# A change to a kernel

A Trainium2 kernel in raw Bass. Each change is traced through the code before it is run; then its result is given, and at the end why.

## The inputs

From the reference program:

~~~python
kernel_name = 'mk_prb_d1_jaxref_r8_a50ee6'
~~~

The reference program's inputs, by name, type and shape:

~~~text
L0_attn_x: float32 [4, 512, 128]
L0_attn_ln1_g: float32 [128]
L0_attn_ln1_b: float32 [128]
L0_attn_ln2_g: float32 [128]
L0_attn_ln2_b: float32 [128]
L0_attn_W_qkv: float32 [128, 384]
L0_attn_W_O: float32 [128, 128]
L0_attn_b_O: float32 [128]
L0_attn_W_ug: float32 [128, 256]
L0_attn_b_ug: float32 [256]
L0_attn_B_w: float32 [128, 128]
L0_attn_A: float32 [128]
L0_attn_C_w: float32 [128, 128]
L0_attn_mlp_W1: float32 [128, 512]
L0_attn_mlp_b1: float32 [512]
L0_attn_mlp_W2: float32 [512, 128]
L0_attn_mlp_b2: float32 [128]
L0_ffn_router_ln_w: float32 [128]
L0_ffn_router_ln_b: float32 [128]
L0_ffn_router_w: float32 [128, 8]
L0_ffn_router_b: float32 [8]
L0_ffn_exp_ln_w: float32 [8, 128]
L0_ffn_exp_ln_b: float32 [8, 128]
L0_ffn_w1: float32 [8, 128, 512]
L0_ffn_b1: float32 [8, 512]
L0_ffn_w2: float32 [8, 512, 128]
L0_ffn_b2: float32 [8, 128]
L0_ffn_out_ln_w: float32 [128]
L0_ffn_out_ln_b: float32 [128]
~~~

## The kernel

This version passes the check below. Parts that the changes do not touch are left out, as marked.

~~~python
from contextlib import ExitStack
import numpy as np
import concourse.bass as bass
from concourse import mybir
ALU = mybir.AluOpType
ACT = mybir.ActivationFunctionType
F32 = mybir.dt.float32
BF16 = mybir.dt.bfloat16
I32 = mybir.dt.int32
U32 = mybir.dt.uint32
AX_X = mybir.AxisListType.X
P = 128
D = 128
NB, SEQ = 4, 512
T = NB * SEQ // P
TB = SEQ // P
H, DH = 16, 8
HG = 4
W = 32
NBLK = SEQ // W
NCH = NBLK // 2
E, FF, K = 8, 512, 2
FC = FF // P
NT = (NB * SEQ * K) // P + E - 1
MB = NB * SEQ // P
EPS = 1e-5
NEG = -1e30
C_ID = 0
C_TRI = C_ID + P
C_HEAD = C_TRI + P
C_BLK = C_HEAD + H
C_MASK = C_BLK + W
C_RESET = C_MASK + 4 * W
C_IE = C_RESET + E * T
C_J = C_IE + E
C_TI = C_J + MB
C_SEL = C_TI + NT
C_ONE = C_SEL + 1
C_ID0 = C_ONE + E
C_PAD = C_ID0 + K * T
C_N = C_PAD + NT
V_G1, V_B1, V_G2, V_B2, V_BU, V_A, V_RW, V_RB = range(8)
V_M1 = 8
V_N = V_M1 + FC
K_W1 = 0
K_W2 = K_W1 + FF
K_EW = K_W2 + FC * D
K_EB = K_EW + 1
K_B1 = K_EB + 1
K_B2 = K_B1 + FC
K_N = K_B2 + D
R_G, R_O, R_M2, R_OB = 0, D, 2 * D, 3 * D
R_N = 4 * D
QR = 32
RP = 3 * QR
RING = 6
STEPS = 12
LEAD = 9
DR = D + 1
MAGIC = 0x5F3759DF
# ... lines 61 to 82 left out
def program(nc, x_d, const_d, vec_d, row_d, wqkv_d, wo_d, wug_d, bw_d, cw_d, m1_d, m2_d,
            rw_d, rb_d, pk_d, ow_d, out_d):
    xs_d = nc.dram_tensor("sorted_rows", (NT * P, DR), F32).ap()
    es_d = nc.dram_tensor("expert_rows", ((K * T + NT) * P, D), F32).ap()
    mm = nc.tensor.matmul
    ctx = ExitStack()
    with ctx:
        def sb(name, shape, dt=F32):
            return ctx.enter_context(nc.sbuf_tensor(name, shape, dt))
        def bank(name):
            return ctx.enter_context(nc.psum_tensor(name, [P, 512], F32))
        def sem(name):
            return ctx.enter_context(nc.semaphore(name))
        const = sb("const", [P, C_N])
        vec = sb("vec", [P, V_N])
        rowp = sb("rowp", [RP, R_N], BF16)
        sel0 = sb("sel0", [RP, P], BF16)
        wqkv = sb("wqkv", [P, 3 * D])
        wo = sb("wo", [P, D])
        wug = sb("wug", [P, 2 * D])
        bw = sb("bw", [P, D])
        cw = sb("cw", [P, D])
        m1 = sb("m1", [P, FF])
        m2 = sb("m2", [P, FC, D])
        rw = sb("rw", [P, E])
        rb = sb("rb", [P, E])
        ow = sb("ow", [P, D])
        wdrive = sb("wdrive", [P, D])
        wv = sb("wv", [P, D])
        identb = sb("identb", [P, P], BF16)
        maskb = sb("maskb", [P, 4 * W], BF16)
        ones = sb("ones", [P, P])
        half = sb("half", [P, T // 2])
        ident = const[:, C_ID:C_ID + P]
        x = sb("x", [P, T, D])
        xn = sb("xn", [P, T, D])
        xrow = sb("xrow", [P, T, DR])
        xhat = xrow[:, :, 0:D]
        xn1T = sb("xn1T", [P, T * P])
        acc = xhat
        st = sb("st", [P, T, 6])
# ... lines 124 to 132 left out
        xa = sb("xa", [P, SEQ])
# ... lines 134 to 137 left out
        vT = sb("vT", [P, SEQ])
# ... lines 139 to 144 left out
        xrT = pr
# ... lines 146 to 151 left out
        spare = sb("spare", [P, 1])
        st2 = sb("st2", [P, TB, 6])
        ln2 = sb("ln2", [P, 8, TB])
        hh = sb("hh", [P, SEQ])
        hT = sb("hT", [P, SEQ])
        gT = sb("gT", [P, FC, SEQ])
        rowf = sc[0:RP, 0, 0:R_N]
        ET = E * T
        early = gT[:, :, :].rearrange("p c n -> p (c n)")
        logit = early[:, 0:ET].rearrange("p (t e) -> p t e", e=E)
        top = early[:, ET:2 * ET].rearrange("p (t e) -> p t e", e=8)
        topi = early[:, 2 * ET:3 * ET].bitcast(U32).rearrange("p (t e) -> p t e", e=8)
        pick = early[:, 3 * ET:5 * ET].rearrange("p (k e t) -> p k e t", k=K, e=E)
        picks, tot, incl, base = (early[:, n * ET:(n + 1) * ET] for n in range(5, 9))
        slotf = early[:, 9 * ET:11 * ET].rearrange("p (k e t) -> p k e t", k=K, e=E)
        cmpj = early[:, 11 * ET:11 * ET + E * MB].rearrange("p (e j) -> p e j", e=E)
        xg = sb("xg", [P, RING, DR])
        ids = sb("ids", [P, RING], I32)
        pk = sb("pk", [P, RING * K_N])
        xeT = sb("xeT", [P, 2, P])
        heT = sb("heT", [P, 2, FF])
        eo = sb("eo", [P, RING, D])
        rowsk = pk[:, 0:K * T * D].rearrange("p (k t d) -> p k t d", k=K, t=T)
        comb = sb("comb", [P, T, D])
        padding = pk[:, 0:NT * DR].rearrange("p (n d) -> p n d", d=DR)
        st3 = sb("st3", [P, T // 2, 6])
        ln3 = sb("ln3", [P, 4, T // 2])
        rstd3 = sb("rstd3", [P, T])
        nmr3 = sb("nmr3", [P, T // 2])
        GA, GB, GC = bank("GA"), bank("GB"), bank("GC")
        S = [bank("S0"), bank("S1")]
        OV, XT, EO = bank("OV"), bank("XT"), bank("EO")
        XT4 = [GA, GB, S[0], S[1]]
        x_in = [sem(f"x_in{b}") for b in range(NB)]
        w_in = sem("w_in")
        wm_in = sem("wm_in")
        wo_in = sem("wo_in")
        xs_zero = sem("xs_zero")
        zero_set = sem("zero_set")
        pool_ids = sem("pool_ids")
        row_ids = sem("row_ids")
        scattered = [sem("scattered0"), sem("scattered1")]
        row_in = [sem(f"row_in{n}") for n in range(RING)]
        pk_in = [sem(f"pk_in{n}") for n in range(RING)]
        row_out = [sem(f"row_out{n}") for n in range(RING)]
        gathered = [sem(f"gathered{b}") for b in range(NB)]
        texp_ready = sem("texp_ready")
        stored = sem("stored")
        pool_const = sem("pool_const")
        xa_ready = sem("xa_ready")
        dve = sem("dve_chain")
        comb_chain = sem("comb_chain")
        dve_setup = sem("dve_setup")
        xh_ready = sem("xh_ready")
        pe_xT = sem("pe_xT")
        act_xT = sem("act_xT")
        act_xn = sem("act_xn")
        nmr_ready = sem("nmr_ready")
        norm1 = sem("norm1")
        act_weigh = sem("act_weigh")
        act_warm = sem("act_warm")
        act_norm3 = sem("act_norm3")
        nmr3_ready = sem("nmr3_ready")
        pool_w3 = sem("pool_w3")
        gates = sem("gates")
# ... lines 217 to 237 left out
        def tok3(ap):
            return ap.rearrange("p (t d) -> p t d", d=D)
        def chain(eng, count):
            def link(ins):
                count[0] += 1
                ins.then_inc(dve, 1)
                eng.wait_ge(dve, count[0])
            return link
        def after(t, k):
            return t[0], t[1] + k
        def tile(t):
            return t[0] * RING + t[1]
        def turn_of(t):
            return t[0] + t[1] // RING
        def exists(t):
            return not isinstance(t[0], int) or 0 <= tile(t) < NT
        def need(eng, semaphore, value):
            if not isinstance(value, int) or value > 0:
                eng.wait_ge(semaphore, value)
        def spread(b):
            heads = [(m, g) for m in range(4) for g in range(HG)]
            n = 6 if isinstance(b, int) and b == 0 else 10
            return heads[:n], heads[n:]
        def sequences(eng, attend, step, start=lambda n: None, end=lambda n: None, unroll=False):
            first = LEAD - 2
            drain = NT - first - (NB - 2) * STEPS
            def lead(n):
                start(n)
                late = n - (STEPS - 2)
                if late >= 0:
                    for s in range(late, late + 1 if n < STEPS - 1 else LEAD):
                        step((0, s - 2))
            attend(0, lead)
            if unroll:
                for b in range(1, NB - 1):
                    attend(b, lambda n: step((0, (b - 1) * STEPS + first + n)))
            else:
                with eng.Fori(1, NB - 1) as b:
                    attend(b, lambda n: step(((b - 1) * (STEPS // RING), first + n)))
            def last(n):
                if n < drain:
                    step((0, NT - drain + n))
                end(n)
            attend(NB - 1, last)
        @block.sync
        def _(sp):
            for b in range(NB):
                sp.dma_start(x[:, b * TB:(b + 1) * TB, :], x_d[b].rearrange("(t p) d -> p t d", p=P)
                             ).then_inc(x_in[b], 16)
            for dst, src in ((const[:, :], const_d), (vec[:, :], vec_d), (rw[:, :], rw_d),
                             (rb[:, :], rb_d.unsqueeze(0).to_broadcast([P, E]))):
                sp.dma_start(dst, src).then_inc(w_in, 16)
            for dst, src in ((wqkv[:, :], wqkv_d), (wug[:, :], wug_d), (bw[:, :], bw_d), (rowf, row_d)):
                sp.dma_start(dst, src).then_inc(wm_in, 16)
            for dst, src in ((wo[:, :], wo_d), (cw[:, :], cw_d), (m1[:, :], m1_d),
                             (m2[:, :, :], m2_d.rearrange("(c p) d -> p c d", p=P)),
                             (ow[:, :], ow_d.unsqueeze(0).to_broadcast([P, D]))):
                sp.dma_start(dst, src).then_inc(wo_in, 16)
            sp.wait_ge(zero_set, 2)
            sp.dma_start(xs_d.rearrange("(n p) d -> p n d", p=P), padding).then_inc(xs_zero, 16)
            def load_packet(t):
                u = t[1] % RING
                need(sp, dve_eo, tile(t) - RING + 1)
                e = sp.value_load(texp[0:1, bass.ds(tile(t), 1)], min_val=0, max_val=E - 1)
                sp.dma_start(pk[:, u * K_N:(u + 1) * K_N], pk_d[bass.ds(e, 1)].rearrange("a p n -> p (a n)")
                             ).then_inc(pk_in[u], 16)
            def load_rows(t):
                u = t[1] % RING
                need(sp, pe_xeT, tile(t) - RING + 1)
                need(sp, pool_ids, tile(t) - RING + 1)
                sp.dma_start(xg[:, u, :], xs_d[bass.ds(tile(t) * P, P), :]).then_inc(row_in[u], 16)
            sp.wait_ge(xs_zero, 16)
            sp.wait_ge(texp_ready, 1)
            for n in range(RING):
                load_packet((0, n))
            for h in range(2):
                sp.wait_ge(scattered[h], 16 * K * T // 2)
            for n in range(RING):
                load_rows((0, n))
            quads = (NT - RING) // RING
            with sp.Fori(0, quads) as j:
                for u in range(RING):
                    load_rows((j, u + RING))
                    load_packet((j, u + RING))
            for n in range((quads + 1) * RING, NT):
                load_rows((0, n))
                load_packet((0, n))
            for u in range(RING):
                sp.wait_ge(row_out[u], 16 * ((NT - 1 - u) // RING + 1))
            for b in range(NB):
                for k in range(K):
                    sp.dma_start(rowsk[:, k, b * TB:(b + 1) * TB, :],
                                 es_d[bass.ds((k * T + b * TB) * P, TB * P), :].rearrange(
                                     "(t p) d -> p t d", p=P)).then_inc(gathered[b], 16)
            def put(tiles):
                sp.dma_start(out_d.rearrange("b (t p) d -> p (b t) d", p=P)[:, tiles, :], comb[:, tiles, :]
                             ).then_inc(stored, 16)
            for b in range(2, NB):
                sp.wait_ge(out_ready, b - 1)
                put(slice(b * TB, b * TB + TB))
            sp.wait_ge(out0_ready, 1)
            put(slice(0, T // 2))
            sp.wait_ge(stored, 16 * (NB - 1))
        @block.gpsimd
        def _(pool):
            pool.memset(half[:, :], -0.5).then_inc(pool_const, 1)
            pool.memset(ones[:, :], 1.0).then_inc(pool_const, 1)
            pool.memset(kx[:, :, :, 0:W], 0.0).then_inc(pool_const, 1)
            pool.wait_ge(pool_const, 3)
            pool.memset(padding[:, :, 0:D], 0.0).then_inc(zero_set, 1)
            pool.wait_ge(w_in, 64)
            pool.tensor_copy(padding[:, :, D:DR].rearrange("p n d -> p (n d)").bitcast(I32),
                             const[:, C_PAD:C_PAD + NT]).then_inc(zero_set, 1)
            for k in range(K):
                for h in range(2):
                    first = h * T // 2
                    if k:
                        pool.wait_ge(scattered[h], 16 * T // 2)
                    pool.tensor_copy(xrow[:, first:first + T // 2, D:DR].rearrange("p t d -> p (t d)").bitcast(I32),
                                     const[:, C_ID0 + k * T + first:C_ID0 + k * T + first + T // 2]
                                     ).then_inc(row_ids, 1)
                    pool.wait_ge(row_ids, 2 * k + h + 1)
                    if k == 0 and h == 0:
                        pool.wait_ge(slots_ready, 1)
                        pool.wait_ge(xs_zero, 16)
                        pool.wait_ge(xh_ready, NB)
                    for t in range(first, first + T // 2):
                        pool.indirect_dma_start(xs_d, bass.IndirectOffsetOnAxis(ap=sloti[:, k, t:t + 1], axis=0),
                                                xrow[:, t, :], None).then_inc(scattered[h], 16)
            def attend(b, beside):
                for n in range(6):
                    beside(n)
                pool.wait_ge(var_ready, b + 1)
                pool.tensor_tensor(ln2[:, 4, :], ln2[:, 3, :], half[:, 0:TB], ALU.pow).then_inc(rstd_ready, 1)
                for n in range(6, STEPS):
                    beside(n)
            def take_ids(t):
                u = t[1] % RING
                pool.wait_ge(row_in[u], 16 * turn_of(t) + 16)
                need(pool, row_out[u], 16 * turn_of(t))
                pool.tensor_copy(ids[:, u:u + 1], xg[:, u, D:DR].bitcast(I32)).then_inc(pool_ids, 1)
            def scatter(t):
                u = t[1] % RING
                pool.wait_ge(dve_eo, tile(t) + 1)
                pool.wait_ge(pool_ids, tile(t) + 1)
                pool.indirect_dma_start(es_d, bass.IndirectOffsetOnAxis(ap=ids[:, u:u + 1], axis=0),
                                        eo[:, u, :], None).then_inc(row_out[u], 16)
            def step(t):
                for part, k in ((take_ids, 2), (scatter, 0)):
                    if exists(after(t, k)):
                        part(after(t, k))
            sequences(pool, attend, step, unroll=True)
            def norm3(h):
                pool.wait_ge(var3_ready, h + 1)
                pool.tensor_tensor(rstd3[:, h * T // 2:(h + 1) * T // 2], ln3[:, 3, :], half[:, :], ALU.pow
                                   ).then_inc(rstd3_ready, 1)
            norm3(0)
            pool.wait_ge(rstd3_ready, 1)
            pool.tensor_tensor(nmr3[:, :], ln3[:, 0, :], rstd3[:, 0:T // 2], ALU.mult).then_inc(nmr3_ready, 1)
            norm3(1)
            pool.wait_ge(act_norm3, 1)
            pool.tensor_tensor(comb[:, 0:T // 2, :], comb[:, 0:T // 2, :],
                               ow[:, :].unsqueeze(1).to_broadcast([P, T // 2, D]), ALU.mult).then_inc(pool_w3, 1)
        @block.scalar
        def _(act):
            def norm(tiles):
                for t in tiles:
                    ins = act.activation(xn[:, t, :], x[:, t, :], ACT.Identity, scale=lnt[:, 5, t:t + 1],
                                         bias=lnt[:, 10, t:t + 1])
                ins.then_inc(norm1, 1)
            act.wait_ge(nmr_ready, 1)
            norm(range(T // 4))
            act.wait_ge(w_in, 64)
            for b in range(NB):
                act.wait_ge(pe_xT, b + 1)
                if b >= 2:
                    act.wait_ge(pe_logit, b - 1)
                act.activation(xrT[:, b % 2, :], XT4[b][:, :], ACT.Identity,
                               scale=vec[:, V_RW:V_RW + 1], bias=vec[:, V_RB:V_RB + 1]).then_inc(act_xT, 1)
                act.activation(xa[:, :] if b == 0 else xn1T[:, b * SEQ:(b + 1) * SEQ], XT4[b][:, :], ACT.Identity,
                               scale=vec[:, V_G1:V_G1 + 1], bias=vec[:, V_B1:V_B1 + 1]
                               ).then_inc(xa_ready if b == 0 else act_xn, 1)
            norm(range(T // 4, T))
            def start(n):
                if n == 1:
                    act.wait_ge(diff_ready, 1)
                    act.activation(gw[:, 2, :], gw[:, 3, :], ACT.Exp).then_inc(diff_exp, 1)
            def warm(function, n):
                need(act, act_warm, n)
                act.activation(spare[:, :], const[:, C_ONE:C_ONE + 1], function).then_inc(act_warm, 1)
            act.sem_inc(act_gelu, FC)
            act.sem_inc(act_y, 1)
            act.wait_ge(pool_const, 3)
            def attend(b, beside):
                act.wait_ge(pe_q, b + 1)
                act.activation(qT[:, :], GA[:, :], ACT.Identity, scale=float(DH) ** -0.5).then_inc(act_q, 1)
                act.wait_ge(pe_k, b + 1)
                act.wait_ge(dve_kx, b + 1)
                need(act, act_kx, b)
                act.activation(kT[:, :], GB[:, :], ACT.Identity).then_inc(act_k, 1)
                beside(0)
                act.wait_ge(pe_drive, b + 1)
                act.wait_ge(dve_scan, b + 1)
                act.activation(drive[:, :], GC[:, :], ACT.Identity, bias=vec[:, V_BU:V_BU + 1]).then_inc(act_drive, 1)
                act.wait_ge(act_k, b + 1)
                act.wait_ge(pe_scores, NCH * b + NCH)
# ... lines 444 to 450 left out
                act.wait_ge(pe_gate, b + 2)
                act.activation(gate[:, :], GB[:, :], ACT.Tanh, scale=0.5).then_inc(act_gate, 1)
                beside(2)
                beside(3)
# ... lines 455 to 459 left out
                act.wait_ge(pe_y, b + 1)
                act.activation(yS[:, :], GA[:, :], ACT.Identity).then_inc(act_y, 1)
                warm(ACT.Gelu, 2 * b + 1)
                for n in range(4, 9):
                    beside(n)
                act.wait_ge(pe_hT, b + 1)
                act.activation(hT[:, :], GB[:, :], ACT.Identity, scale=vec[:, V_G2:V_G2 + 1],
                               bias=vec[:, V_B2:V_B2 + 1]).then_inc(act_hT, 1)
                beside(9)
                act.wait_ge(pe_mlp2, b + 1)
                for c in range(FC):
                    act.wait_ge(pe_mlp1, FC * b + c + 1)
                    act.activation(gT[:, c, :], [GA, GB, GC, GA][c][:, :], ACT.Gelu,
                                   bias=vec[:, V_M1 + c:V_M1 + c + 1]).then_inc(act_gelu, 1)
                for n in range(10, STEPS):
                    beside(n)
            def gelu(t):
                u, i = t[1] % 2, tile(t)
                act.wait_ge(pe_he, i + 1)
                need(act, pe_eo, i - 1)
                b1 = (t[1] % RING) * K_N + K_B1
                for c in range(FC):
                    ins = act.activation(heT[:, u, c * P:(c + 1) * P], S[u][:, c * P:(c + 1) * P], ACT.Gelu,
                                         bias=pk[:, b1 + c:b1 + c + 1])
                ins.then_inc(act_he, 1)
            def rows_T(t):
                i, u, w = tile(t), t[1] % 2, (t[1] % RING) * K_N
                act.wait_ge(pe_xeT, i + 1)
                act.wait_ge(pk_in[t[1] % RING], 16 * turn_of(t) + 16)
                need(act, pe_he, i - 1)
                act.activation(xeT[:, u, :], XT[:, 0:P], ACT.Identity, scale=pk[:, w + K_EW:w + K_EW + 1],
                               bias=pk[:, w + K_EB:w + K_EB + 1]).then_inc(act_xeT, 1)
            def step(t):
                for part, k in ((rows_T, 2), (gelu, 1)):
                    if exists(after(t, k)):
                        part(after(t, k))
            sequences(act, attend, step, start=start)
            act.wait_ge(gates, 3)
            for b in range(NB // 2, NB):
                act.wait_ge(gathered[b], 16 * K)
                for t in range(b * TB, (b + 1) * TB):
                    act.activation(comb[:, t, :], rowsk[:, 0, t, :], ACT.Identity, scale=gw[:, 0, t:t + 1])
                    ins = act.activation(rowsk[:, 1, t, :], rowsk[:, 1, t, :], ACT.Identity, scale=gw[:, 1, t:t + 1])
            ins.then_inc(act_weigh, 1)
            act.wait_ge(nmr3_ready, 1)
            for t in range(T // 2):
                ins = act.activation(comb[:, t, :], comb[:, t, :], ACT.Identity, scale=rstd3[:, t:t + 1],
                                     bias=nmr3[:, t:t + 1])
            ins.then_inc(act_norm3, 1)
        @block.tensor
        def _(pe):
            pe.wait_ge(w_in, 64)
            def turn(b):
                pe.wait_ge(xh_ready, b + 1)
                for t in range(TB):
                    last = nc.tensor.transpose(XT4[b][:, t * P:(t + 1) * P],
                                               xhat[:, b * TB + t, :], ident)
                last.then_inc(pe_xT, 1)
            def route(b):
                pe.wait_ge(act_xT, b + 1)
                for t in range(TB):
                    n = b * TB + t
                    last = mm(GC[:, n * E:(n + 1) * E], xrT[:, b % 2, t * P:(t + 1) * P], rw[:, :],
                              start=True, stop=True)
                last.then_inc(pe_logit, 1)
            turn(0)
            for b in range(NB):
                if b + 1 < NB:
                    turn(b + 1)
                route(b)
            def start(n):
                if n == 0:
                    pe.wait_ge(picks_ready, 1)
                    pe.wait_ge(pool_const, 3)
                    mm(XT[:, 0:ET], const[:, C_TRI:C_TRI + P], picks, start=True, stop=True)
                    mm(EO[:, 0:ET], ones[:, :], picks, start=True, stop=True).then_inc(pe_rank, 1)
            pe.sem_inc(pe_scores, NCH)
            pe.sem_inc(pe_gate, 1)
            pe.sem_inc(pe_pv, 1)
            pe.sem_inc(pe_mlp2, 1)
            pe.wait_ge(dve_setup, 7)
            pe.wait_ge(act_xn, 1)
            pe.wait_ge(logit_read, 1)
            def bias_row(out, at):
                mm(out, sel0[:, :], rowp[:, at:at + D].unsqueeze(1).to_broadcast([RP, TB, D]),
                   start=True, stop=False, skip_group_check=True)
            def sums(out, h):
                q, k = slice(h * SEQ // 2, (h + 1) * SEQ // 2), slice(h * NBLK // 2, (h + 1) * NBLK // 2)
                for s in range(2):
                    for g in range(HG):
                        last = mm(out[g * W:(g + 1) * W, q], const[:, C_BLK:C_BLK + W], pT[:, k, g, s, :],
                                  start=(s == 0), stop=(s == 1), skip_group_check=True)
                last.then_inc(pe_den, 1)
            def per_tile(out, lhs, rhs, h=None):
                for t in range(TB) if h is None else range(h * TB // 2, (h + 1) * TB // 2):
                    last = mm(out[:, t * P:(t + 1) * P], lhs[:, t * P:(t + 1) * P], rhs, start=False,
                              stop=(t == TB - 1), skip_group_check=True)
                return last
            def pv(kb, first):
                n = 2 if kb + 1 < NBLK else 1
                lo = pT[:, kb, 0, 1, :]
                for g in range(HG):
                    rhs = bass.AP(lo.tensor, lo.offset + g * 2 * W, [list(lo.ap[0]), [HG * 2 * W - W, n], [1, W]])
                    last = mm(OV[g * W:(g + 1) * W, kb * W:(kb + n) * W], vx[:, kb, g * W:(g + 1) * W], rhs,
                              start=first, stop=(kb == NBLK - 1), skip_group_check=True)
                return last
            def attend(b, beside):
                pe.wait_ge(xa_ready, b + 1)
                pe.wait_ge(act_gelu, FC * b + 4)
                mm(GA[:, :], wqkv[:, 0:D], xa[:, :], start=True, stop=True).then_inc(pe_q, 1)
                mm(GB[:, :], wqkv[:, D:2 * D], xa[:, :], start=True, stop=True).then_inc(pe_k, 1)
                beside(0)
                mm(GC[:, :], wdrive[:, :], xa[:, :], start=True, stop=True).then_inc(pe_drive, 1)
                pe.wait_ge(act_q, b + 1)
                mm(GA[:, :], wv[:, :], xa[:, :], start=True, stop=True).then_inc(pe_v, 1)
                pe.wait_ge(act_k, b + 1)
                bias_row(GB[:, :], R_G)
                per_tile(GB, xa, wug[:, D:2 * D]).then_inc(pe_gate, 1)
                for n in range(1, 4):
                    beside(n)
                pe.wait_ge(dve_kx, b + 2)
                pe.wait_ge(act_kx, b + 1)
                if isinstance(b, int) and b == 0:
                    pe.wait_ge(act_xn, NB - 1)
                    pe.wait_ge(wo_in, 16 * 5)
                else:
                    pe.wait_ge(act_he, min(NT, (b - 1) * STEPS + LEAD - 2 + 5) if isinstance(b, int) else
                               (b - 1) * STEPS + LEAD - 2 + 5)
                for c in range(NCH + 3):
                    if c < NCH:
# ... lines 590 to 593 left out
                        for k in range(2):
                            j = 2 * c + k
                            for m in range(4):
                                last = mm(S[c % 2][m * W:(m + 1) * W, k * 256:(k + 1) * 256],
                                          qT[:, j * W:(j + 1) * W], kx[:, m, :, j * W:(j + 2) * W],
                                          start=False, stop=(k == 1), skip_group_check=True)
                        last.then_inc(pe_scores, 1)
                    if c == 3:
                        pe.wait_ge(dve_scan, b + 2)
                        pe.wait_ge(dve_vx, b + 1)
                        for t in range(TB):
                            last = mm(GA[:, t * P:(t + 1) * P], states[:, t * P:(t + 1) * P], cw[:, :],
                                      start=True, stop=True)
                        last.then_inc(pe_y, 1)
                        pe.wait_ge(dve_acc, b + 1)
                    if c >= 3:
# ... lines 610 to 617 left out
                last = pv(NBLK - 1, False)
                last.then_inc(pe_pv, 1)
                pe.wait_ge(act_gate, b + 1)
                sums(GB, 1)
# ... lines 622 to 625 left out
                for h in range(2):
                    pe.wait_ge(dve_oT, 2 * b + h + 1)
                    last = per_tile(GC, oT, wo[:, :], h)
                last.then_inc(pe_attn, 1)
                for n in range(5, 9):
                    beside(n)
                pe.wait_ge(dve_h, b + 1)
                for t in range(TB):
                    last = nc.tensor.transpose(GB[:, t * P:(t + 1) * P], hh[:, t * P:(t + 1) * P], ident)
                last.then_inc(pe_hT, 1)
                beside(9)
                pe.wait_ge(act_hT, b + 1)
# ... lines 638 to 648 left out
                for c in range(FC):
                    pe.wait_ge(act_gelu, FC * b + c + 5)
                    for t in range(TB):
                        last = mm(OV[:, t * P:(t + 1) * P], gT[:, c, t * P:(t + 1) * P], m2[:, c, :],
                                  start=False, stop=(c == FC - 1), skip_group_check=True)
                last.then_inc(pe_mlp2, 1)
                for n in range(11, STEPS):
                    beside(n)
            def rows_T(t):
                i, u = tile(t), t[1] % RING
                pe.wait_ge(row_in[u], 16 * turn_of(t) + 16)
                need(pe, act_xeT, i)
                nc.tensor.transpose(XT[:, 0:P], xg[:, u, 0:D], ident).then_inc(pe_xeT, 1)
            def layer1(t):
                i, u, w = tile(t), t[1] % 2, (t[1] % RING) * K_N + K_W1
                pe.wait_ge(act_xeT, i + 1)
                pe.wait_ge(pk_in[t[1] % RING], 16 * turn_of(t) + 16)
                need(pe, act_he, i - 1)
                for c in range(FC):
                    last = mm(S[u][:, c * P:(c + 1) * P], pk[:, w + c * P:w + (c + 1) * P], xeT[:, u, :],
                              start=True, stop=True)
                last.then_inc(pe_he, 1)
            def layer2(t):
                i, u, w = tile(t), t[1] % 2, (t[1] % RING) * K_N + K_W2
                pe.wait_ge(act_he, i + 1)
                need(pe, dve_eo, i)
                for c in range(FC):
                    last = mm(EO[:, 0:P], heT[:, u, c * P:(c + 1) * P], pk[:, w + c * P:w + (c + 1) * P],
                              start=(c == 0), stop=(c == FC - 1))
                last.then_inc(pe_eo, 1)
            def step(t):
                for part, k in ((rows_T, 2), (layer1, 1), (layer2, 0)):
                    if exists(after(t, k)):
                        part(after(t, k))
            sequences(pe, attend, step, start=start)
        @block.vector
        def _(v):
# ... lines 686 to 688 left out
            def moments(stats, out, done=dve):
                me, ve, mo, vo = (stats[:, :, n] for n in (1, 2, 4, 5))
                tt(out[:, 0, :], me, mo, ALU.add).then_inc(done, 1)
                tt(out[:, 1, :], me, mo, ALU.subtract).then_inc(done, 1)
                tt(out[:, 2, :], ve, vo, ALU.add).then_inc(done, 1)
                return 3
# ... lines 695 to 705 left out
            v.wait_ge(dve, count[0])
            ts(lnt[:, 0, :], lnt[:, 0, :], 0.5, None, ALU.mult).then_inc(dve, 1)
            count[0] += 1
            link(tt(lnt[:, 1, :], lnt[:, 1, :], lnt[:, 1, :], ALU.mult))
# ... lines 710 to 718 left out
                link(tt(w, y, y, ALU.mult))
                link(stt(w, w, -0.5, a, ALU.mult, ALU.mult))
                link(stt(y, w, 1.5, y, ALU.add, ALU.mult))
            tt(lnt[:, 7, :], lnt[:, 5, :], lnt[:, 6, :], ALU.mult).then_inc(dve, 1)
            count[0] += 1
            stt(lnt[:, 10, :], lnt[:, 0, :], -1.0, lnt[:, 5, :], ALU.mult, ALU.mult).then_inc(nmr_ready, 1)
            v.wait_ge(dve, count[0])
            for b in range(NB):
                for t in range(TB * b, TB * b + TB):
                    ins = ts(xhat[:, t, :], x[:, t, :], lnt[:, 0, t:t + 1], lnt[:, 7, t:t + 1], ALU.subtract, ALU.mult)
                ins.then_inc(xh_ready, 1)
            v.wait_ge(w_in, 64)
            v.wait_ge(wm_in, 64)
            tt(wdrive[:, :], bw[:, :], wug[:, 0:D], ALU.add).then_inc(dve_setup, 1)
            v.tensor_copy(wv[:, :].rearrange("p (m g d) -> p m g d", m=4, g=HG),
                          wqkv[:, 2 * D:3 * D].rearrange("p (g m d) -> p m g d", g=HG, m=4)).then_inc(dve_setup, 1)
            v.tensor_copy(identb[:, :], ident).then_inc(dve_setup, 1)
            v.tensor_copy(maskb[:, :], const[:, C_MASK:C_MASK + 4 * W]).then_inc(dve_setup, 1)
            link(tt(rowf[:, R_M2:R_M2 + D], rowf[:, R_M2:R_M2 + D], rowf[:, R_OB:R_OB + D], ALU.add))
            link(v.tensor_copy(rowp[:, :], rowf))
            link(tt(rowf, rowf, rowp[:, :], ALU.subtract))
            v.tensor_copy(rowp[QR:2 * QR, :], rowf[QR:2 * QR]).then_inc(dve_setup, 1)
            link(v.tensor_copy(rowp[2 * QR:RP, :], rowf[2 * QR:RP]))
            link(tt(rowf[2 * QR:RP], rowf[2 * QR:RP], rowp[2 * QR:RP, :], ALU.subtract))
            v.tensor_copy(rowp[2 * QR:RP, :], rowf[2 * QR:RP]).then_inc(dve_setup, 1)
            v.wait_ge(pool_const, 3)
            ts(sel0[:, :], ones[0:RP, :], const[0:RP, C_SEL:C_SEL + 1], None, ALU.mult).then_inc(dve_setup, 1)
            v.wait_ge(pe_logit, NB)
            link(tt(logit[:, :, :], GC[:, 0:T * E].rearrange("p (t e) -> p t e", e=E),
                    rb[:, :].unsqueeze(1).to_broadcast([P, T, E]), ALU.add))
            v.sem_inc(logit_read, 1)
            for t in range(T):
                ins = v.max(top[:, t, :], logit[:, t, :])
            link(ins)
            for t in range(T):
                ins = v.max_index(topi[:, t, :], top[:, t, :], logit[:, t, :])
            link(ins)
            link(v.tensor_copy(topf[:, :, :].rearrange("p k t -> p t k"), topi[:, :, 0:K]))
            for k in range(K):
                ins = tt(pick[:, k, :, :], topf[:, k, :].unsqueeze(1).to_broadcast([P, E, T]),
                         const[:, C_IE:C_IE + E].unsqueeze(2).to_broadcast([P, E, T]), ALU.is_equal)
            link(ins)
            tt(picks[:, :].rearrange("p (e t) -> p e t", e=E), pick[:, 0, :, :], pick[:, 1, :, :], ALU.add
               ).then_inc(picks_ready, 1)
            tt(gw[:, 3, :], top[:, :, 1], top[:, :, 0], ALU.subtract).then_inc(diff_ready, 1)
            v.wait_ge(pe_rank, 1)
            link(v.tensor_copy(tot[:, :], EO[:, 0:E * T]))
# ... lines 766 to 789 left out
            def start(n):
                if n == 4:
                    v.wait_ge(diff_exp, 1)
                    ts(gw[:, 3, :], gw[:, 2, :], 1.0, None, ALU.add).then_inc(gates, 1)
                    v.wait_ge(gates, 1)
                    v.reciprocal(gw[:, 0, :], gw[:, 3, :]).then_inc(gates, 1)
                    v.wait_ge(gates, 2)
                    tt(gw[:, 1, :], gw[:, 2, :], gw[:, 0, :], ALU.mult).then_inc(gates, 1)
            CH = 12
            k0 = count[0]
            def attend(b, beside):
                n = [0]
                def link1(ins):
                    n[0] += 1
                    ins.then_inc(dve, 1)
                    v.wait_ge(dve, b * CH + k0 + n[0])
# ... lines 806 to 818 left out
                tt(vx[:, :, :].rearrange("p k (g m d) -> p (k g) m d", g=HG, m=4),
                   vT[:, :].rearrange("p (n d) -> p n d", d=DH).unsqueeze(2).to_broadcast([P, NBLK * HG, 4, DH]),
                   const[:, C_BLK:C_BLK + W].rearrange("p (m d) -> p m d", m=4).unsqueeze(1).to_broadcast(
                       [P, NBLK * HG, 4, DH]), ALU.mult).then_inc(dve_vx, 1)
                beside(3)
                v.wait_ge(act_drive, b + 1)
# ... lines 825 to 839 left out
                        v.wait_ge(act_exp, NCH * b + i + 1)
                        v.transpose(pT[:, 2 * i:2 * i + 2, :, :, :].rearrange("p a g s q -> p (a g s q)"),
                                    pr[:, i % 2, :]).then_inc(dve_pT, 1)
                for h in range(2):
                    q = slice(h * SEQ // 2, (h + 1) * SEQ // 2)
                    v.wait_ge(pe_den, 2 * b + h + 1)
                    v.reciprocal(rden[:, q], [GC, GB][h][:, q]).then_inc(dve_rden, 1)
                    v.wait_ge(dve_rden, 2 * b + h + 1)
                    v.wait_ge(pe_pv, b + 2)
                    tt(oT[:, q], OV[:, q], rden[:, q], ALU.mult).then_inc(dve_oT, 1)
                beside(4)
                v.wait_ge(act_y, b + 2)
                v.wait_ge(norm1, 2)
                link1(tt(mix[:, 0, :], yS[:, :], xn[:, bass.ds(b * TB, TB), :].rearrange("p t d -> p (t d)"), ALU.add))
                v.wait_ge(pe_attn, b + 1)
                tt(mix[:, 1, :], GC[:, :], yS[:, :], ALU.subtract).then_inc(dve_attn, 1)
                v.wait_ge(dve_attn, b + 1)
                v.wait_ge(act_gate, b + 1)
                link1(stt(mix[:, 2, :], gate[:, :], 1.0, mix[:, 1, :], ALU.add, ALU.mult))
                link1(stt(x2[:, :], mix[:, 2, :], 0.5, mix[:, 0, :], ALU.mult, ALU.add))
                beside(5)
                for t in range(TB):
                    ins = v.bn_stats(st2[:, t, :], x2[:, t * D:(t + 1) * D])
                link1(ins)
                n[0] += moments(st2, ln2)
# ... lines 865 to 867 left out
                link1(stt(ln2[:, 2, :], ln2[:, 1, :], D / 4, ln2[:, 2, :], ALU.mult, ALU.add))
                ts(ln2[:, 3, :], ln2[:, 2, :], 1.0 / D, EPS, ALU.mult, ALU.add).then_inc(var_ready, 1)
                if not (isinstance(b, int) and b == NB - 1):
                    v.wait_ge(pe_gate, b + 2)
                    v.tensor_copy(xa[:, :], xn1T[:, bass.ds((b + 1) * SEQ, SEQ)]).then_inc(xa_ready, 1)
                beside(6)
                v.wait_ge(rstd_ready, b + 1)
# ... lines 875 to 890 left out
            def finish(t):
                i, u, w = tile(t), t[1] % RING, (t[1] % RING) * K_N + K_B2
                v.wait_ge(pe_eo, i + 1)
                need(v, row_out[u], 16 * turn_of(t))
                tt(eo[:, u, :], EO[:, 0:P], pk[:, w:w + D], ALU.add).then_inc(dve_eo, 1)
            def step(t):
                if exists(t):
                    finish(t)
            HT2 = T // 2
            def combine(h):
                n = [h * 9]
                tiles = range(h * HT2, (h + 1) * HT2)
                def link3(ins):
                    n[0] += 1
                    ins.then_inc(comb_chain, 1)
                    v.wait_ge(comb_chain, n[0])
                if h == 0:
                    for t in tiles:
                        v.wait_ge(gathered[t // TB], 16 * K)
                        ins = ts(comb[:, t, :], rowsk[:, 0, t, :], gw[:, 0, t:t + 1], None, ALU.mult)
                    link3(ins)
# ... lines 912 to 927 left out
                link3(stt(ln3[:, 2, :], ln3[:, 1, :], D / 4, ln3[:, 2, :], ALU.mult, ALU.add))
                ts(ln3[:, 3, :], ln3[:, 2, :], 1.0 / D, EPS, ALU.mult, ALU.add).then_inc(var3_ready, 1)
                return n[0]
            sequences(v, attend, step, start=start, end=lambda n: combine(0) if n == 10 else None)
# ... lines 932 to 944 left out
def kernel(**inputs):
# ... lines 946 to 948 left out
    def at(n):
        return a["L0_attn_" + n]
    def ft(n):
        return a["L0_ffn_" + n]
    bug = at("b_ug")
    vec = np.concatenate(
        [np.stack([at("ln1_g"), at("ln1_b"), at("ln2_g"), at("ln2_b"), bug[:D], at("A"), ft("router_ln_w"),
                   ft("router_ln_b")]), at("mlp_b1").reshape(FC, P)]).T
# ... lines 957 to 970 left out
    args = [nc.dram_tensor(f"in_{n}", v.shape, mybir.dt.from_np(v.dtype), kind="ExternalInput").ap()
            for n, v in arrays.items()]
    out = nc.dram_tensor("out_0", (NB, SEQ, D), F32, kind="ExternalOutput").ap()
# ... lines 974 to 977 left out
~~~

## The check

Each version is built for the chip and then run in the instruction-level simulator with its race detector on. The run must end, and the outputs must be finite and agree with the reference within bounds. A version can fail by a data race, a semaphore race, a deadlock, NaN or inf, wrong values, a read of memory that it has not written, or a refusal by the build. The simulator fills memory that was never written with NaN and refuses most reads of bytes that still belong to an earlier tile.

## Change 1, to the kernel above

~~~diff
--- before.py
+++ after.py
@@ -104,7 +104,7 @@
         cw = sb("cw", [P, D])
         m1 = sb("m1", [P, FF])
         m2 = sb("m2", [P, FC, D])
-        rw = sb("rw", [P, E])
+        rw = sb("rw", [P, W])
         rb = sb("rb", [P, E])
         ow = sb("ow", [P, D])
         wdrive = sb("wdrive", [P, D])
@@ -164,6 +164,7 @@
         pick = early[:, 3 * ET:5 * ET].rearrange("p (k e t) -> p k e t", k=K, e=E)
         picks, tot, incl, base = (early[:, n * ET:(n + 1) * ET] for n in range(5, 9))
         slotf = early[:, 9 * ET:11 * ET].rearrange("p (k e t) -> p k e t", k=K, e=E)
+        logitq = vT[:, :]
         cmpj = early[:, 11 * ET:11 * ET + E * MB].rearrange("p (e j) -> p e j", e=E)
         xg = sb("xg", [P, RING, DR])
         ids = sb("ids", [P, RING], I32)
@@ -188,6 +189,7 @@
         wo_in = sem("wo_in")
         xs_zero = sem("xs_zero")
         zero_set = sem("zero_set")
+        rw_set = sem("rw_set")
         pool_ids = sem("pool_ids")
         row_ids = sem("row_ids")
         scattered = [sem("scattered0"), sem("scattered1")]
@@ -201,7 +203,7 @@
         xa_ready = sem("xa_ready")
         dve = sem("dve_chain")
         comb_chain = sem("comb_chain")
-        dve_setup = sem("dve_setup")
+        pool_setup = sem("pool_setup")
         xh_ready = sem("xh_ready")
         pe_xT = sem("pe_xT")
         act_xT = sem("act_xT")
@@ -256,7 +258,7 @@
                 eng.wait_ge(semaphore, value)
         def spread(b):
             heads = [(m, g) for m in range(4) for g in range(HG)]
-            n = 6 if isinstance(b, int) and b == 0 else 10
+            n = 4 if isinstance(b, int) and b == 0 else 10
             return heads[:n], heads[n:]
         def sequences(eng, attend, step, start=lambda n: None, end=lambda n: None, unroll=False):
             first = LEAD - 2
@@ -284,7 +286,7 @@
             for b in range(NB):
                 sp.dma_start(x[:, b * TB:(b + 1) * TB, :], x_d[b].rearrange("(t p) d -> p t d", p=P)
                              ).then_inc(x_in[b], 16)
-            for dst, src in ((const[:, :], const_d), (vec[:, :], vec_d), (rw[:, :], rw_d),
+            for dst, src in ((const[:, :], const_d), (vec[:, :], vec_d), (rw[:, 0:E], rw_d),
                              (rb[:, :], rb_d.unsqueeze(0).to_broadcast([P, E]))):
                 sp.dma_start(dst, src).then_inc(w_in, 16)
             for dst, src in ((wqkv[:, :], wqkv_d), (wug[:, :], wug_d), (bw[:, :], bw_d), (rowf, row_d)):
@@ -340,6 +342,7 @@
             sp.wait_ge(stored, 16 * (NB - 1))
         @block.gpsimd
         def _(pool):
+            pool.memset(rw[:, E:W], 0.0).then_inc(rw_set, 1)
             pool.memset(half[:, :], -0.5).then_inc(pool_const, 1)
             pool.memset(ones[:, :], 1.0).then_inc(pool_const, 1)
             pool.memset(kx[:, :, :, 0:W], 0.0).then_inc(pool_const, 1)
@@ -348,6 +351,30 @@
             pool.wait_ge(w_in, 64)
             pool.tensor_copy(padding[:, :, D:DR].rearrange("p n d -> p (n d)").bitcast(I32),
                              const[:, C_PAD:C_PAD + NT]).then_inc(zero_set, 1)
+            pool.wait_ge(wm_in, 64)
+            pool.tensor_tensor(wdrive[:, :], bw[:, :], wug[:, 0:D], ALU.add).then_inc(pool_setup, 1)
+            pool.tensor_copy(wv[:, :].rearrange("p (m g d) -> p m g d", m=4, g=HG),
+                             wqkv[:, 2 * D:3 * D].rearrange("p (g m d) -> p m g d", g=HG, m=4)
+                             ).then_inc(pool_setup, 1)
+            pool.tensor_copy(identb[:, :], ident).then_inc(pool_setup, 1)
+            pool.tensor_copy(maskb[:, :], const[:, C_MASK:C_MASK + 4 * W]).then_inc(pool_setup, 1)
+            pool.tensor_tensor(sel0[:, :], ones[0:RP, :], const[0:RP, C_SEL:C_SEL + 1].to_broadcast([RP, P]),
+                               ALU.mult).then_inc(pool_setup, 1)
+            pool.tensor_tensor(rowf[:, R_M2:R_M2 + D], rowf[:, R_M2:R_M2 + D], rowf[:, R_OB:R_OB + D], ALU.add
+                               ).then_inc(pool_setup, 1)
+            pool.wait_ge(pool_setup, 6)
+            pool.tensor_copy(rowp[:, :], rowf).then_inc(pool_setup, 1)
+            pool.wait_ge(pool_setup, 7)
+            pool.tensor_tensor(rowf, rowf, rowp[:, :], ALU.subtract).then_inc(pool_setup, 1)
+            pool.wait_ge(pool_setup, 8)
+            pool.tensor_copy(rowp[QR:2 * QR, :], rowf[QR:2 * QR]).then_inc(pool_setup, 1)
+            pool.wait_ge(pool_setup, 9)
+            pool.tensor_copy(rowp[2 * QR:RP, :], rowf[2 * QR:RP]).then_inc(pool_setup, 1)
+            pool.wait_ge(pool_setup, 10)
+            pool.tensor_tensor(rowf[2 * QR:RP], rowf[2 * QR:RP], rowp[2 * QR:RP, :], ALU.subtract
+                               ).then_inc(pool_setup, 1)
+            pool.wait_ge(pool_setup, 11)
+            pool.tensor_copy(rowp[2 * QR:RP, :], rowf[2 * QR:RP]).then_inc(pool_setup, 1)
             for k in range(K):
                 for h in range(2):
                     first = h * T // 2
@@ -408,17 +435,23 @@
             act.wait_ge(nmr_ready, 1)
             norm(range(T // 4))
             act.wait_ge(w_in, 64)
+            def first_norm(b):
+                act.activation(xa[:, :] if b == 0 else xn1T[:, b * SEQ:(b + 1) * SEQ], XT4[b][:, :], ACT.Identity,
+                               scale=vec[:, V_G1:V_G1 + 1], bias=vec[:, V_B1:V_B1 + 1]
+                               ).then_inc(xa_ready if b == 0 else act_xn, 1)
             for b in range(NB):
                 act.wait_ge(pe_xT, b + 1)
                 if b >= 2:
                     act.wait_ge(pe_logit, b - 1)
                 act.activation(xrT[:, b % 2, :], XT4[b][:, :], ACT.Identity,
                                scale=vec[:, V_RW:V_RW + 1], bias=vec[:, V_RB:V_RB + 1]).then_inc(act_xT, 1)
-                act.activation(xa[:, :] if b == 0 else xn1T[:, b * SEQ:(b + 1) * SEQ], XT4[b][:, :], ACT.Identity,
-                               scale=vec[:, V_G1:V_G1 + 1], bias=vec[:, V_B1:V_B1 + 1]
-                               ).then_inc(xa_ready if b == 0 else act_xn, 1)
-            norm(range(T // 4, T))
+                if b == 0:
+                    first_norm(0)
+            for b in range(1, NB):
+                first_norm(b)
             def start(n):
+                if n == 2:
+                    norm(range(T // 4, T))
                 if n == 1:
                     act.wait_ge(diff_ready, 1)
                     act.activation(gw[:, 2, :], gw[:, 3, :], ACT.Exp).then_inc(diff_exp, 1)
@@ -509,6 +542,7 @@
         @block.tensor
         def _(pe):
             pe.wait_ge(w_in, 64)
+            pe.wait_ge(rw_set, 1)
             def turn(b):
                 pe.wait_ge(xh_ready, b + 1)
                 for t in range(TB):
@@ -517,9 +551,9 @@
                 last.then_inc(pe_xT, 1)
             def route(b):
                 pe.wait_ge(act_xT, b + 1)
-                for t in range(TB):
-                    n = b * TB + t
-                    last = mm(GC[:, n * E:(n + 1) * E], xrT[:, b % 2, t * P:(t + 1) * P], rw[:, :],
+                for q in range(4):
+                    last = mm(GC[q * W:(q + 1) * W, b * P:(b + 1) * P], rw[:, :],
+                              xrT[:, b % 2, :].rearrange("p (t q j) -> p t q j", q=4, j=W)[:, :, q, :],
                               start=True, stop=True)
                 last.then_inc(pe_logit, 1)
             turn(0)
@@ -537,7 +571,7 @@
             pe.sem_inc(pe_gate, 1)
             pe.sem_inc(pe_pv, 1)
             pe.sem_inc(pe_mlp2, 1)
-            pe.wait_ge(dve_setup, 7)
+            pe.wait_ge(pool_setup, 5)
             pe.wait_ge(act_xn, 1)
             pe.wait_ge(logit_read, 1)
             def bias_row(out, at):
@@ -573,6 +607,7 @@
                 pe.wait_ge(act_q, b + 1)
                 mm(GA[:, :], wv[:, :], xa[:, :], start=True, stop=True).then_inc(pe_v, 1)
                 pe.wait_ge(act_k, b + 1)
+                pe.wait_ge(pool_setup, 12)
                 bias_row(GB[:, :], R_G)
                 per_tile(GB, xa, wug[:, D:2 * D]).then_inc(pe_gate, 1)
                 for n in range(1, 4):
@@ -728,23 +763,9 @@
                     ins = ts(xhat[:, t, :], x[:, t, :], lnt[:, 0, t:t + 1], lnt[:, 7, t:t + 1], ALU.subtract, ALU.mult)
                 ins.then_inc(xh_ready, 1)
             v.wait_ge(w_in, 64)
-            v.wait_ge(wm_in, 64)
-            tt(wdrive[:, :], bw[:, :], wug[:, 0:D], ALU.add).then_inc(dve_setup, 1)
-            v.tensor_copy(wv[:, :].rearrange("p (m g d) -> p m g d", m=4, g=HG),
-                          wqkv[:, 2 * D:3 * D].rearrange("p (g m d) -> p m g d", g=HG, m=4)).then_inc(dve_setup, 1)
-            v.tensor_copy(identb[:, :], ident).then_inc(dve_setup, 1)
-            v.tensor_copy(maskb[:, :], const[:, C_MASK:C_MASK + 4 * W]).then_inc(dve_setup, 1)
-            link(tt(rowf[:, R_M2:R_M2 + D], rowf[:, R_M2:R_M2 + D], rowf[:, R_OB:R_OB + D], ALU.add))
-            link(v.tensor_copy(rowp[:, :], rowf))
-            link(tt(rowf, rowf, rowp[:, :], ALU.subtract))
-            v.tensor_copy(rowp[QR:2 * QR, :], rowf[QR:2 * QR]).then_inc(dve_setup, 1)
-            link(v.tensor_copy(rowp[2 * QR:RP, :], rowf[2 * QR:RP]))
-            link(tt(rowf[2 * QR:RP], rowf[2 * QR:RP], rowp[2 * QR:RP, :], ALU.subtract))
-            v.tensor_copy(rowp[2 * QR:RP, :], rowf[2 * QR:RP]).then_inc(dve_setup, 1)
-            v.wait_ge(pool_const, 3)
-            ts(sel0[:, :], ones[0:RP, :], const[0:RP, C_SEL:C_SEL + 1], None, ALU.mult).then_inc(dve_setup, 1)
             v.wait_ge(pe_logit, NB)
-            link(tt(logit[:, :, :], GC[:, 0:T * E].rearrange("p (t e) -> p t e", e=E),
+            link(v.transpose(logitq, GC[:, :]))
+            link(tt(logit[:, :, :], logitq.rearrange("p (t e) -> p t e", e=W)[:, :, 0:E],
                     rb[:, :].unsqueeze(1).to_broadcast([P, T, E]), ALU.add))
             v.sem_inc(logit_read, 1)
             for t in range(T):
~~~

### Trace

1. The diff, hunk by hunk.
- `rw` grows from [P, E] to [P, W], 8 to 32 columns.
- `logitq` is a new name for `vT[:, :]`, [128, 512].
- New semaphore `rw_set`; `dve_setup` becomes `pool_setup`.
- `spread(0)` splits the heads 4/12 instead of 6/10.
- The `rw` load targets `rw[:, 0:E]`, on `w_in`.
- GpSimd zeroes `rw[:, E:W]` and increments `rw_set`.
- The setup of `wdrive`, `wv`, `identb`, `maskb`, `sel0`, `rowf`, `rowp` moves to GpSimd, 12 increments of `pool_setup`.
- ScalarE writes `xn1T` for b = 1..3 after the `xrT` loop; `norm(range(T // 4, T))` moves to `start(2)`.
- TensorE waits on `rw_set`; `route` makes `rw` stationary and writes GC by quadrant.
- TensorE waits `pool_setup >= 5` before attention, `>= 12` before `bias_row(GB, R_G)`.
- VectorE loses the setup with its `wm_in` and `pool_const` waits, and transposes GC into `logitq`.

2. `rw`. The DMA writes columns 0..7, the memset columns 8..31: disjoint bytes. TensorE waits `w_in >= 64` (four DMAs) and `rw_set >= 1` before any `route`. Both writers precede the reader.

3. `route` and the transpose. T = 16, TB = 4, W = 32. `route(b)` writes `GC[q*32:(q+1)*32, b*128:(b+1)*128]` with lhsT [128, 32] and a moving operand of 4 × 32 elements, so GC[q*32+e, b*128+t*32+j] is the logit of expert e for token t*128+q*32+j. Four b and four q cover all 128 × 512 elements. Each matmul has `start=True, stop=True`, so a later clearing of written-bits harms no open sum. The Trainium skill, "VectorE: DVE Perf Modes", states that the VectorE transpose turns 32×32 blocks independently and writes SBUF. Hence logitq[q*32+j, n*32+e] with n = b*4+t, which is what `"p (t e) -> p t e", e=W` and `[:, :, 0:E]` read. One PSUM input, after `pe_logit >= 4`; `link` orders the add after it, and `logit_read` follows both, ahead of the `pe_drive` matmul into GC. The indices agree.

4. `logitq` aliases `vT`. The attention writer of `vT` is left out. Whatever it copies comes from the `pe_v` matmul, issued after `logit_read >= 1`, which follows the last read of `logitq`. The alias is dead in time.

5. GpSimd setup, operands. All are SBUF, no PSUM operand. `wm_in >= 64` covers `wqkv`, `wug`, `bw`, `rowf`; `w_in >= 64` covers `const`; `pool_const >= 3` at the top covers `ones`. Increments 1..6 come from independent instructions (`wdrive`, `wv`, `identb`, `maskb`, `sel0`, the `rowf` add). The chain: wait 6, copy `rowp` (7); wait 7, subtract (8); wait 8, copy rows 32..63 (9); wait 9, copy rows 64..95 (10); wait 10, subtract (11); wait 11, copy (12). Every read-after-write in the chain has a wait, and 12 matches TensorE's count.

6. Is `pe.wait_ge(pool_setup, 5)` ambiguous? Six instructions are in flight without a wait among them, and the value 5 is meant as the first five. The Trainium skill, "GPSIMD Engine Reference", states that each core starts instruction N+1 once its own share of N is done, and that an instruction completes when all eight cores are done, idle ones included. Each core takes them in order, so instruction 6 cannot have all cores done before 1..5. Its warning concerns data across cores, which the chain waits of step 5 cover. The value 5 therefore means `wdrive`, `wv`, `identb`, `maskb`, `sel0`.

7. Removed VectorE waits. The remaining printed VectorE lines do not read `wqkv`, `wug`, `bw`, `rowf` or `ones`. TensorE used to learn `wm_in` through `dve_setup`; it now learns it through `pool_setup >= 5`, before the matmuls on `wqkv`. `rowp` is read by `bias_row` only, first after `pool_setup >= 12`. `rowf` lives in `sc`; other users of `sc` are left out. Six `link` calls go, one comes; `k0 = count[0]` is computed, so the chain counts follow.

8. Is `pool_const >= 3` lost for VectorE, given `memset(kx[:, :, :, 0:W])`? TensorE's `start(0)` waits on it before `pe_rank`, and `start(0)` is `beside(0)` in `attend(0)`; VectorE waits `pe_rank >= 1` before its own `attend`. The order survives by that path.

9. `xn1T` reordering: who overwrites XT4 = [GA, GB, S0, S1]? Before, ScalarE read each bank twice in a row; now the second reads of GB, S0, S1 come after the loop, raising `act_xn` to 1, 2, 3 in that order. GA: `first_norm(0)` increments `xa_ready`, and `attend(0)` waits `xa_ready >= 1` before the q matmul. GB: `pe.wait_ge(act_xn, 1)` precedes the k matmul, and increment 1 is `first_norm(1)` on GB; the earlier `xrT` read was awaited in `route(1)`. S0 and S1: `pe.wait_ge(act_xn, NB - 1)` precedes the scores for b = 0. Does `layer1` reach S earlier? In `lead`, `late = n - 10`, so steps start at n = 10, after that wait. All four banks are released before reuse.

10. Deadlock in that loop? ScalarE b = 2 waits `pe_xT >= 3`, `pe_logit >= 1`; TensorE issues turn(0), turn(1), route(0), turn(2), route(1), turn(3), route(2), route(3), each route needing only `act_xT`. No cycle. GpSimd's setup waits only on DMAs and itself and precedes its `slots_ready` wait, so TensorE's `pool_setup` waits do not depend on routing.

11. The moved `norm`. It runs at `beside(2)` of ScalarE's `attend(0)`, once, since `start` is called only from `lead`. It writes `xn[:, 4:16]` and makes `norm1` 2. VectorE waits `norm1 >= 2` after `beside(4)`. Could ScalarE's path to `beside(2)` need something VectorE does after that wait? The printed waits (`pe_q`, `pe_k`, `pe_drive`, `pe_gate >= 2`, `diff_ready`) are all produced earlier; `pe_gate` reaches 2 from the initial `sem_inc` plus `per_tile` of b = 0. Inputs `x` and `lnt[:, 5]`, `lnt[:, 10]` are covered by `nmr_ready`; no printed line rewrites them. The neighbours write `gate` and later tiles, not `xn`.

12. `spread`. Both halves come from one list, `heads[:n]` and `heads[n:]`, so all 16 heads stay assigned. Its callers, and the `kx` writers, are left out of `attend`.

13. `row_ids` and the scatter follow the setup unchanged, with their waits intact. Space grows by 96 bytes per partition, and the semaphores by one.

14. Weighing. No printed line yields a fault. The riskiest new accesses are the late ScalarE reads of GB, S0 and S1, closed by `pe.wait_ge(act_xn, 1)` and `pe.wait_ge(act_xn, NB - 1)`, then the `rowp` read, closed by `pe.wait_ge(pool_setup, 12)`. Residual risk lies in the left-out users of `sc` and `vT` and in the new GpSimd operands. The forecast is a pass.

Verdict before the run: it passes the check (chance of passing: 66 in 100).

### Result

The version failed with a data race.

~~~text
RaceCondition: Serialization hazard (Pool instruction with Q7 core 0 reading SBUF partitions 64-79 then Pool instruction with Q7 core 4 reading SBUF partitions 64-79): the earlier instruction is Pool instruction #23 and engine Pool is only synchronized with Pool instructions through #22 when the current instruction issues; two Q7 cores both reading, or both writing, the same 16 SBUF partitions at the same time can corrupt data and hang the Pool engine (seen on trn2 hardware). Make the Pool engine wait for the earlier instruction's completion before it issues the current one.
Earlier instruction:
I-467 :  PL TensorCopy wait:S[pool_setup]>=11 out=[dt.bfloat16@rowp_set+32768:[[512, 32], [1, 512]]] in=[dt.float32@sc_set+65536:[[1024, 32], [1, 512]]]  update:S[pool_setup]++1
Current instruction:
I-468 :  PL TensorCopy out=[dt.int32@xrow_set+128:[[2064, 128], [129, 8]]] in=[dt.float32@const_set+632:[[703, 128], [1, 8]]]  update:S[row_ids]++1
~~~

## Trying a fix

The message pairs two Pool copies. The earlier, I-467, is the last `rowp[2 * QR:RP, :]` copy: it starts at partition 2 * QR = 64, so Q7 core 0 reads 64-79. The current one, I-468, is the first `xrow` id copy: it reads `const` from partition 0, so core 4 reads 64-79. I-467 carries `wait:S[pool_setup]>=11`; I-468 carries no wait, so Pool is synchronized only through #22 while I-467 is #23. The change set this off by ending the moved setup with a copy that nothing on Pool awaits. Its other copies that start at 32 or 64 have waits 8 to 11 in front and waits 9 to 11 behind. The repair here awaits increment 12 before the next Pool instruction starting at 0; once, ahead of `for k in range(K)`, suffices.

~~~diff
--- before.py
+++ after.py
@@ -376,4 +376,5 @@
             pool.wait_ge(pool_setup, 11)
             pool.tensor_copy(rowp[2 * QR:RP, :], rowf[2 * QR:RP]).then_inc(pool_setup, 1)
+            pool.wait_ge(pool_setup, 12)
             for k in range(K):
                 for h in range(2):
~~~

Twelve increments of `pool_setup` precede the new wait, all from Pool, so it is always satisfied and the `xrow` copy issues only after the last `rowp` copy has completed. No count or space changes, and no deadlock can arise. Every other printed Pool compute operand starts at partition 0. The remaining risk is a second fault that this one hid, in the left-out users of `sc`, `vT` and `ones`, or in the quadrant writes of `route`. A pass is likely. Chance of passing: 77 in 100.

The patched version passed the check.

The pass confirms that awaiting the last `rowp` copy was all that the check lacked; the patched version was not run on a chip. The wait cures the fault and gives up only the overlap of that copy with the first `xrow` copy. Two slips: the two other copies that start at 32 or 64 have waits 8 and 9 in front and waits 9 and 10 behind, and "Every other printed Pool compute operand starts at partition 0" overlooks the second subtract, whose operands start at 64, with wait 10 in front and wait 11 behind.

## Why change 1 failed

The deciding rule comes from the message: two Q7 cores must not both read, or both write, the same 16 partitions at once, even with no tensor in common. Before the change the first `xrow` copy followed the 128-partition `padding` copy, where each core keeps its own partitions, and the `rowp` copies ran on VectorE. The message reports corruption and hangs seen on trn2 hardware.

The trace in hindsight. Step 13 passed over the spot: "`row_ids` and the scatter follow the setup unchanged, with their waits intact." It assumed that unchanged lines keep their protection, but the first `xrow` copy had a new predecessor, and `if k:` skips the `scattered` wait ahead of it. Step 5 ended at "Every read-after-write in the chain has a wait" and read 12 only as TensorE's count; the failing version had no GpSimd wait for 12. Step 6 took the hazard between cores to concern stale data alone.

The printed code showed a copy that starts at partition `2 * QR` = 64 followed directly by a 128-partition copy. That pair deserved a question.

Two slips in step 7: five `link` calls go and one comes, not six and one, and `rowp` is also read by the two GpSimd subtracts, not "by `bias_row` only". Step 11's list of printed waits also leaves out `dve_kx`, `dve_scan`, `act_k` and `pe_scores`, which ScalarE waits on in `attend(0)` before `beside(2)`.

To carry over. When setup code moves onto GpSimd, check each compute instruction whose operands start at a nonzero partition against the Pool compute instructions before and after it that no wait separates from it, the first unchanged instruction after the block included. The cores are counted from each operand's start partition. If two different cores both read or both write the same 16 partitions, even of different tensors, look for a wait on the earlier instruction's completion.
